# A change to a kernel

A Trainium2 kernel in Tile for eight cores. Each change is traced through the code before it is run; then its result is given, and at the end why.

## The inputs

From the reference program:

~~~python
kernel_name = 'mk_conv_attn_hybrid_d2_conv_nchw256_r2_dcbaa4'
~~~

The reference program's inputs, by name, type and shape, before any split over the cores:

~~~text
x: bfloat16 [4, 128, 32, 32]
L0_conv_Wq: bfloat16 [16, 128]
L0_conv_bq: bfloat16 [16]
L0_conv_Wk: bfloat16 [16, 128]
L0_conv_bk: bfloat16 [16]
L0_conv_Wv: bfloat16 [128, 128]
L0_conv_bv: bfloat16 [128]
L0_conv_gamma: bfloat16 [1]
L1_attn_qkv_w: bfloat16 [128, 2048]
L1_attn_qkv_b: bfloat16 [2048]
L1_attn_lunchbox: bfloat16 [128, 32]
L1_attn_proj_w: bfloat16 [1024, 128]
L1_attn_proj_b: bfloat16 [128]
L1_ffn_router_w: bfloat16 [8, 128]
L1_ffn_w1: bfloat16 [8, 341, 128]
L1_ffn_w2: bfloat16 [8, 128, 341]
L1_ffn_w3: bfloat16 [8, 341, 128]
~~~

## The kernel

This version passes the check below.

~~~python
import concourse.bass as bass
import concourse.tile as tile
from concourse import mybir
from concourse.masks import make_identity
from concourse.replica_groups import get_cc_xor_peer_info
BF = mybir.dt.bfloat16
F32 = mybir.dt.float32
AF = mybir.ActivationFunctionType
OP = mybir.AluOpType
AX = mybir.AxisListType
ET = mybir.EngineType
NE = 8
NH = 341
OFF = (0, 128, 213)
CUT = (0, 256, 384, 512)
OUT = ((0,), (1, 2))
def input_shard_spec():
    return {"x": (("core_a", "core_b"), None, None, None)}
def _popcount(info):
    return bin(info.peer_dma_mask).count("1")
def kernel(tc, ins, outs):
    nc = tc.nc
    out = outs[0][:, :, :, :]
    ins = {k: a[tuple(slice(None) for _ in a.shape)] for k, a in ins.items()}
    with (
        tc.sbuf_pool(name="const", bufs=1) as cp,
        tc.sbuf_pool(name="work", bufs=4) as wp,
        tc.manual_schedule(),
    ):
        _body(tc, nc, ins, out, cp, wp)
def _body(tc, nc, ins, out, cp, wp):
    def sb(name, shape, dt=BF):
        return cp.tile(shape, dt, name=name)
    def route(arm, to_rank):
        return get_cc_xor_peer_info(arm.logical, (arm.logical % 8) ^ to_rank, node_id_4=arm.node_id_4)
    def flat(a):
        return a.rearrange("p a b -> p (a b)")
    ps1 = tc.psum_pool(name="ps1", bufs=1)
    pp = ps1.__enter__()
    S = [pp.tile([128, 2, 512], F32, name=f"S{k}") for k in range(3)]
    K = [pp.tile([128, 512], F32, name=f"K{k}") for k in range(2)]
    KB = [k[:].bitcast(BF) for k in K]
    SB = [flat(k[:]).bitcast(BF) for k in S]
    xs = sb("xs", [128, 2, 512])
    ident = sb("ident", [128, 128])
    perm = sb("perm", [128, 128])
    wqk = sb("wqk", [16, 2, 128])
    bqc = sb("bqc", [16, 1])
    wv = sb("wv", [128, 128])
    gam = sb("gam", [128, 1])
    bvr = sb("bvr", [1, 128])
    pbr = sb("pbr", [1, 128])
    pbb = sb("pbb", [128, 128])
    tpb = [sb(f"tpb{i}", [128, 128], F32) for i in range(2)]
    tph = sb("tph", [128, 2, 128])
    qkvw = sb("qkvw", [128, 2, 512])
    brow = sb("brow", [8, 128])
    lb = sb("lb", [128, 32])
    pw = sb("pw", [128, 8, 128])
    rw = sb("rw", [8, 128])
    w1t = sb("w1t", [128, 2656])
    w3t = sb("w3t", [128, 2656])
    wtl = sb("wtl", [128, 2, 128])
    wtt = sb("wtt", [128, 2, 128])
    w2t = sb("w2t", [128, 3, 1024])
    ones = sb("ones", [1, 128])
    junk = sb("junk", [128, 512])
    eps5 = sb("eps5", [128, 1], F32)
    permf = sb("permf", [128, 128], F32)
    xin = ins["x"][0].rearrange("c h w -> c (h w)")
    nc.sync.dma_start(out=wqk[:, 1, :], in_=ins["L0_conv_Wk"])
    for arm in tc.SwitchCoreId([ET.SP], n=128):
        s = arm.logical % 2
        nc.sync.dma_start(out=xs[:, 0, :], in_=xin[:, 512 * s:512 * (s + 1)])
        nc.sync.dma_start(out=xs[:, 1, :], in_=xin[:, 512 * (1 - s):512 * (2 - s)])
    nc.scalar.dma_start(out=wqk[:, 0, :], in_=ins["L0_conv_Wq"])
    nc.scalar.dma_start(out=wv[:], in_=ins["L0_conv_Wv"])
    nc.scalar.preload_act_table_set("natural_log_exp_and_others")
    nc.scalar.dma_start(out=rw[:], in_=ins["L1_ffn_router_w"])
    nc.scalar.dma_start(out=lb[:], in_=ins["L1_attn_lunchbox"])
    nc.vector.memset(junk[:], 0.0)
    nc.vector.memset(ones[:], 1.0)
    nc.vector.memset(eps5[:], 1e-5)
    lno = [sb(f"lno{k}", [128, 258]) for k in range(2)]
    for k in range(2):
        nc.vector.memset(lno[k][:, 256:258], 0.0)
    make_identity(nc, ident[:])
    nc.gpsimd.dma_start(out=bqc[:], in_=ins["L0_conv_bq"].unsqueeze(1))
    nc.gpsimd.dma_start(out=gam[:], in_=ins["L0_conv_gamma"].unsqueeze(0).to_broadcast([128, 1]))
    nc.gpsimd.dma_start(out=bvr[:], in_=ins["L0_conv_bv"].unsqueeze(0))
    nc.gpsimd.dma_start(out=pbr[:], in_=ins["L1_attn_proj_b"].unsqueeze(0))
    for arm in tc.SwitchCoreId([ET.Pool], n=128):
        s = arm.logical % 2
        for qv in range(2):
            lo = 1024 * qv + 512 * s
            nc.gpsimd.dma_start(out=qkvw[:, qv, :], in_=ins["L1_attn_qkv_w"][:, lo:lo + 512])
            nc.gpsimd.dma_start(
                out=brow[4 * qv:4 * qv + 4, :],
                in_=ins["L1_attn_qkv_b"][lo:lo + 512].rearrange("(h d) -> h d", h=4),
            )
        for hf in range(2):
            nc.gpsimd.tensor_copy(
                out=perm[:, 64 * hf:64 * hf + 64], in_=ident[:, 64 * (hf ^ s):64 * (hf ^ s) + 64]
            )
    nc.gpsimd.tensor_copy(out=permf[:], in_=perm[:])
    nc.gpsimd.dma_start(out=pbb[:], in_=ins["L1_attn_proj_b"].unsqueeze(0).to_broadcast([128, 128]))
    w1f = ins["L1_ffn_w1"].rearrange("e h c -> (e h) c")
    w3f = ins["L1_ffn_w3"].rearrange("e h c -> (e h) c")
    w2f = ins["L1_ffn_w2"].rearrange("e c h -> (e c) h")
    for j in range(3):
        nc.sync.dma_start_transpose(out=w2t[:, j, :], in_=w2f[:, OFF[j]:OFF[j] + 128])
    nc.sync.dma_start_transpose(out=w1t[:], in_=w1f[0:2656, :])
    nc.sync.dma_start_transpose(out=w3t[:], in_=w3f[0:2656, :])
    nc.sync.dma_start(out=pw[:], in_=ins["L1_attn_proj_w"].rearrange("(j d) c -> d j c", j=8))
    nc.sync.dma_start(out=wtl[:, 0, :], in_=w1f[2600:2728, :])
    nc.sync.dma_start(out=wtl[:, 1, :], in_=w3f[2600:2728, :])
    lnp = [sb(f"lnp{k}", [128, 258]) for k in range(2)]
    NP = len(CUT) - 1
    ya = [sb(f"ya{g}", [128, 8, CUT[o[-1] + 1] - CUT[o[0]]]) for g, o in enumerate(OUT)]
    yo = [sb(f"yo{g}", [128, CUT[o[-1] + 1] - CUT[o[0]]]) for g, o in enumerate(OUT)]
    ccx = tc.collective(
        replica_groups=[list(range(8))], shared_outs=[lnp[0][:], lnp[1][:]] + [y[:] for y in ya], sems=2 + NP
    )
    cc = ccx.__enter__()
    def warm(n, ps, cols=128):
        for _ in range(n):
            nc.tensor.matmul(ps[:, 0:cols], junk[:, 0:128], junk[:, 0:cols], start=True, stop=True)
    a_sb = sb("a_sb", [128, 128])
    b_sb = sb("b_sb", [128, 1], F32)
    u = sb("u", [128, 512])
    wvt = sb("wvt", [128, 128])
    vt = sb("vt", [128, 8, 128])
    gamf = sb("gamf", [128, 1], F32)
    xres = sb("xres", [128, 512])
    warm(4, S[1][:, 1, :], 512)
    warm(2, S[1][:, 1, :])
    nc.tensor.matmul(S[2][:, 0, 0:128], wqk[:, 0, :], wqk[:, 1, :], start=True, stop=True)
    nc.vector.tensor_scalar(out=a_sb[:], in0=S[2][:, 0, 0:128], scalar1=0.25, scalar2=None, op0=OP.mult)
    warm(4, S[1][:, 1, :])
    nc.tensor.matmul(K[0][:, 0:1], wqk[:, 1, :], bqc[:], start=True, stop=True)
    nc.vector.tensor_scalar(out=b_sb[:], in0=K[0][:, 0:1], scalar1=0.25, scalar2=None, op0=OP.mult)
    nc.tensor.matmul(S[1][:, 0, 0:128], a_sb[:], xs[:, 0, 0:128], start=True, stop=True)
    nc.tensor.matmul(S[2][:, 0, 0:384], a_sb[:], xs[:, 0, 128:512], start=True, stop=True)
    nc.tensor.transpose(KB[1][:, 0:128], wv[:], ident[:])
    warm(2, S[0][:, 1, :])
    nc.vector.tensor_scalar(out=u[:, 0:128], in0=S[1][:, 0, 0:128], scalar1=b_sb[:], scalar2=None, op0=OP.add)
    nc.scalar.activation(out=u[:, 128:512], in_=S[2][:, 0, 0:384], func=AF.Identity, bias=b_sb[:])
    nc.vector.tensor_copy(out=wvt[:], in_=KB[1][:, 0:128])
    nc.vector.tensor_copy(out=gamf[:], in_=gam[:])
    rs = sb("rs", [128, 4], F32)
    nmax = sb("nmax", [128, 4], F32)
    rr = sb("rr", [128, 4], F32)
    t = sb("t", [128, 4, 128], F32)
    lnt = sb("lnt", [128, 4, 128])
    mv = sb("mv", [128, 4, 2], F32)
    st = sb("st", [128, 4, 6], F32)
    lv = sb("lv", [128, 4], F32)
    rstd = sb("rstd", [128, 4], F32)
    mv2 = sb("mv2", [128, 4, 2], F32)
    st2 = sb("st2", [128, 4, 6], F32)
    lv2 = sb("lv2", [128, 4], F32)
    rstd2 = sb("rstd2", [128, 4], F32)
    p = [sb(f"p{i}", [128, 1024]) for i in range(4)]
    pt = [sb(f"pt{i}", [128, 8, 128]) for i in range(4)]
    lsum = sb("lsum", [128, 1], F32)
    lsc = sb("lsc", [128, 1], F32)
    nmr = sb("nmr", [128, 4], F32)
    def scores(i):
        for b in range(2):
            nc.tensor.matmul(S[i % 3][:, b, :], u[:, 128 * i:128 * i + 128], xs[:, b, :], start=True, stop=True)
    def rowmax(i):
        nc.vector.tensor_reduce(
            out=nmax[:, i:i + 1], in_=flat(S[i % 3][:]), axis=AX.X, op=OP.max, negate=True
        )
    def expo(i):
        nc.scalar.activation(
            out=p[i][:], in_=flat(S[i % 3][:]), func=AF.Exp, bias=nmax[:, i:i + 1], accum_out=rs[:, i:i + 1]
        )
    def values(half):
        nc.tensor.matmul(
            K[1 - half][:], ones[:], bvr[:].unsqueeze(1).to_broadcast([1, 4, 128]), start=True, stop=False,
            skip_group_check=True,
        )
        for m in range(4):
            nc.tensor.matmul(
                K[1 - half][:, 128 * m:128 * m + 128], xs[:, half, 128 * m:128 * m + 128], wvt[:], start=False,
                stop=m == 3, skip_group_check=True,
            )
    def values_out(half):
        nc.scalar.activation(
            out=flat(vt[:, 4 * half:4 * half + 4, :]), in_=K[1 - half][:], func=AF.Copy, scale=gamf[:]
        )
    def ptrans(i, m0, m1, ps):
        for m in range(m0, m1):
            nc.tensor.transpose(ps[:, 128 * (m - m0):128 * (m - m0) + 128], p[i][:, 128 * m:128 * m + 128], ident[:])
    def pcopy(i, m0, m1, ps, eng):
        eng(out=flat(pt[i][:, m0:m1, :]), in_=ps[:, 0:128 * (m1 - m0)])
    def o_slot(i):
        return K[i % 2][:, 0:128]
    def attend(i):
        for m in range(8):
            nc.tensor.matmul(o_slot(i), pt[i][:, m, :], vt[:, m, :], start=m == 0, stop=m == 7)
    def recip(i):
        nc.vector.reciprocal(out=rr[:, i:i + 1], in_=rs[:, i:i + 1])
    def t_out(i):
        nc.vector.scalar_tensor_tensor(
            out=t[:, i, :], in0=o_slot(i), scalar=rr[:, i:i + 1], in1=xres[:, 128 * i:128 * i + 128],
            op0=OP.mult, op1=OP.add,
        )
    def bn(src, i, st, mv):
        nc.vector.bn_stats(out=st[:, i, :], in_=src[:, i, :])
    def ag(i, st, mv):
        nc.vector.bn_aggr(out=mv[:, i, :], in_=st[:, i, :])
    def root(i, mv, lv, rstd, n=1):
        j = i + n
        nc.scalar.activation(out=lv[:, i:j], in_=mv[:, i:j, 1], func=AF.Ln, bias=eps5[:])
        nc.scalar.activation(out=rstd[:, i:j], in_=lv[:, i:j], func=AF.Exp, scale=-0.5)
    def norm(dst, src, i, mv, rstd):
        nc.vector.tensor_scalar(
            out=dst[:, i, :], in0=src[:, i, :], scalar1=mv[:, i, 0:1], scalar2=rstd[:, i:i + 1],
            op0=OP.subtract, op1=OP.mult,
        )
    def norm_act(dst, src, i, mv, rstd):
        nc.scalar.activation(
            out=dst[:, i, :], in_=src[:, i, :], func=AF.Identity, scale=rstd[:, i:i + 1], bias=nmr[:, i:i + 1]
        )
    def shift(i, mv, rstd, n=1):
        nc.vector.scalar_tensor_tensor(
            out=nmr[:, i:i + n], in0=mv[:, i:i + n, 0], scalar=-1.0, in1=rstd[:, i:i + n], op0=OP.mult, op1=OP.mult
        )
    def lntrans(k):
        for q in range(2):
            nc.tensor.transpose(BB[2 * k][:, 128 * q:128 * q + 128], lnt[:, 2 * k + q, :], ident[:])
    def lnout(k):
        with nc.allow_low_precision(reason="the sum is an operand of a bf16 matmul"):
            nc.scalar.activation(
                out=lno[k][:, 0:256], in_=BB[2 * k][:, 0:256], func=AF.Copy, accum_out=lno[k][:, 256:257]
            )
    scores(0)
    values(0)
    scores(1)
    values(1)
    scores(2)
    rowmax(0)
    values_out(0)
    expo(0)
    rowmax(1)
    values_out(1)
    expo(1)
    scores(3)
    rowmax(2)
    ptrans(0, 0, 8, KB[1])
    for i in range(4):
        nc.tensor.transpose(KB[0][:, 128 * i:128 * i + 128], xs[:, 0, 128 * i:128 * i + 128], ident[:])
    expo(2)
    rowmax(3)
    expo(3)
    nc.vector.tensor_copy(out=xres[:], in_=KB[0][:, 0:512])
    ptrans(1, 0, 8, SB[1])
    pcopy(0, 0, 8, KB[1], nc.vector.tensor_copy)
    pcopy(1, 0, 8, SB[1], nc.vector.tensor_copy)
    ptrans(2, 0, 4, SB[2])
    ptrans(2, 4, 8, SB[2][:, 1024:2048])
    attend(0)
    pcopy(2, 0, 4, SB[2], nc.vector.tensor_copy)
    pcopy(2, 4, 8, SB[2][:, 1024:2048], nc.scalar.copy)
    nc.vector.reciprocal(out=rr[:], in_=rs[:])
    t_out(0)
    attend(1)
    ptrans(3, 0, 4, SB[0])
    ptrans(3, 4, 8, SB[1])
    pcopy(3, 0, 4, SB[0], nc.scalar.copy)
    nc.vector.tensor_reduce(out=lsum[:], in_=lb[:], axis=AX.X, op=OP.add)
    bn(t, 0, st, mv)
    t_out(1)
    pcopy(3, 4, 8, SB[1], nc.vector.tensor_copy)
    attend(2)
    attend(3)
    bn(t, 1, st, mv)
    ag(0, st, mv)
    t_out(2)
    ag(1, st, mv)
    root(0, mv, lv, rstd, 2)
    bn(t, 2, st, mv)
    t_out(3)
    ag(2, st, mv)
    root(2, mv, lv, rstd)
    bn(t, 3, st, mv)
    nc.vector.tensor_scalar(out=lsc[:], in0=lsum[:], scalar1=128.0 ** -0.5, scalar2=None, op0=OP.mult)
    ag(3, st, mv)
    norm(lnt, t, 0, mv, rstd)
    norm(lnt, t, 1, mv, rstd)
    root(3, mv, lv, rstd)
    norm(lnt, t, 2, mv, rstd)
    norm(lnt, t, 3, mv, rstd)
    ps1.__exit__(None, None, None)
    ps2 = tc.psum_pool(name="ps2", bufs=1, reuse_waits="tile")
    pq = ps2.__enter__()
    B = [pq.tile([128, 512], F32, name=f"B{k}") for k in range(8)]
    BB = [k[:].bitcast(BF) for k in B]
    nc.tensor.matmul(B[5][:, 0:8], brow[:], ident[0:8, 0:8], start=True, stop=True)
    nc.tensor.matmul(B[5][:, 8:16], rw[:], ident[0:8, 0:8], start=True, stop=True)
    def m_slot(h):
        return B[(6, 7, 4, 5)[h]][:, 0:128]
    def mix_start(h):
        if h < 2:
            nc.tensor.matmul(m_slot(h), ones[:], pbr[:], start=True, stop=False)
            nc.tensor.matmul(m_slot(h), permf[:], t[:, h, :], start=False, stop=False)
        elif h == 2:
            nc.tensor.matmul(m_slot(h), permf[:], tpb[0][:], start=True, stop=False)
        else:
            for p in range(2):
                nc.tensor.matmul(m_slot(h), perm[:], tph[:, p, :], start=p == 0, stop=False)
    for i in range(2):
        nc.gpsimd.tensor_tensor(out=tpb[i][:], in0=t[:, 2 + i, :], in1=pbb[:], op=OP.add)
    nc.gpsimd.tensor_copy(out=tph[:, 0, :], in_=tpb[1][:])
    nc.gpsimd.tensor_tensor(out=tph[:, 1, :], in0=tpb[1][:], in1=tph[:, 0, :], op=OP.subtract)
    mix_start(0)
    mix_start(1)
    mix_start(2)
    def proj_sum(j0, j1):
        for j in range(j0, j1):
            nc.tensor.matmul(B[5][:, 128:256], ident[:], pw[:, j, :], start=j == 0, stop=j == 7)
    proj_sum(0, 5)
    lntrans(0)
    proj_sum(5, 8)
    lnout(0)
    if True:
        def send():
            for arm in tc.SwitchCoreId([ET.Pool], n=128):
                r = route(arm, (arm.logical % 8) ^ 1)
                for k in range(2):
                    cc.remote_dma(
                        lnp[k][:], lno[k][:], remote_sem=cc.sems[k], pid=r.peer_pid,
                        routing_id=r.peer_routing_id, dma_engine_mask=r.peer_dma_mask,
                    )
        def receive(k):
            for arm in tc.SwitchCoreId([ET.Pool], n=128):
                r = route(arm, (arm.logical % 8) ^ 1)
                cc.wait_inc(cc.sems[k], _popcount(r), acquire=[lnp[k][:]])
        v = sb("v", [128, 4, 2, 2, 256])
        rwt = sb("rwt", [128, 8])
        bvh = sb("bvh", [128, 4], F32)
        bql = sb("bql", [128, 4], F32)
        g = sb("g", [128, 4], F32)
        qs = sb("qs", [128, 1])
        bvg = sb("bvg", [128, 4])
        pws = sb("pws", [128, 128])
        def vbank(sl, k, b):
            return B[((1, 3), (0, 2), (1, 3), (0, 2))[2 * sl + k][b]]
        def vproj(sl, k, heads=range(4)):
            src = (lno, lnp)[sl][k]
            for h in heads:
                nc.tensor.matmul(
                    vbank(sl, k, h // 2)[:, 256 * (h % 2):256 * (h % 2) + 256], qkvw[:, 1, 128 * h:128 * h + 128],
                    src[:, 0:256], start=True, stop=True,
                )
        def vout(sl, k, b, eng):
            eng(
                out=v[:, 2 * b:2 * b + 2, sl, k, :],
                in_=vbank(sl, k, b)[:, 0:512].rearrange("p (h n) -> p h n", h=2),
            )
        def qproj(src, i):
            for h in range(4):
                nc.tensor.matmul(
                    B[5][:, 16 + h:17 + h], qkvw[:, 0, 128 * h:128 * h + 128], src,
                    start=i + h == 0, stop=i == 2, skip_group_check=True,
                )
        for w in range(2):
            nc.tensor.transpose(BB[5][:, 512 + 128 * w:640 + 128 * w], wtl[:, w, :], ident[:])
        nc.vector.tensor_copy(out=flat(wtt[:]), in_=BB[5][:, 512:768])
        lntrans(1)
        lnout(1)
        send()
        vproj(0, 0)
        vout(0, 0, 0, nc.scalar.copy)
        nc.vector.tensor_copy(out=bvh[:], in_=B[5][:, 4:8])
        nc.vector.tensor_copy(out=rwt[:], in_=B[5][:, 8:16])
        nc.vector.tensor_scalar(
            out=bql[:], in0=B[5][:, 0:4], scalar1=lsc[:], scalar2=1024.0, op0=OP.mult, op1=OP.mult
        )
        nc.vector.tensor_copy(out=pws[:], in_=B[5][:, 128:256])
        with nc.allow_low_precision(reason="the sum is an operand of a bf16 matmul"):
            nc.vector.tensor_tensor(out=qs[:], in0=lno[0][:, 256:257], in1=lno[1][:, 256:257], op=OP.add)
        vout(0, 0, 1, nc.vector.tensor_copy)
        vproj(0, 1)
        qproj(qs[:], 0)
        vout(0, 1, 0, nc.scalar.copy)
        vout(0, 1, 1, nc.vector.tensor_copy)
        receive(0)
        qproj(lnp[0][:, 256:257], 1)
        vproj(1, 0, (0, 1))
        vout(1, 0, 0, nc.scalar.copy)
        receive(1)
        qproj(lnp[1][:, 256:257], 2)
        vproj(1, 1, (0, 1))
        vproj(1, 0, (2, 3))
        vproj(1, 1, (2, 3))
        nc.vector.scalar_tensor_tensor(
            out=g[:], in0=B[5][:, 16:20], scalar=lsc[:], in1=bql[:], op0=OP.mult, op1=OP.add
        )
        pg = [sb(f"pg{h}", [128, 8, 128]) for h in range(4)]
        def scale_proj(h, j0=0, j1=8):
            nc.vector.tensor_scalar(
                out=pg[h][:, j0:j1, :], in0=pw[:, j0:j1, :], scalar1=g[:, h:h + 1], scalar2=None, op0=OP.mult
            )
        nc.gpsimd.tensor_tensor(
            out=flat(pg[3][:]), in0=flat(pw[:]), in1=g[:, 3:4].to_broadcast([128, 1024]), op=OP.mult
        )
        nc.gpsimd.memset(w2t[0:43, 2, :], 0.0)
        scale_proj(0, 0, 4)
        scale_proj(0, 4, 8)
        nc.vector.tensor_tensor(out=bvg[:], in0=bvh[:], in1=g[:], op=OP.mult)
        for h in range(2):
            nc.scalar.copy(out=v[:, h, 1, 1, :], in_=vbank(1, 1, 0)[:, 256 * h:256 * h + 256])
        vout(1, 0, 1, nc.scalar.copy)
        scale_proj(1)
        scale_proj(2)
        vout(1, 1, 1, nc.scalar.copy)
        t2b = sb("t2b", [128, 4, 128])
        xn = sb("xn", [128, 4, 128])
        xt = sb("xt", [128, 2, 2, 256])
        def mix(h):
            vh = v[:, h].rearrange("d a b (p j) -> d (a b p) j", j=8)
            for j in range(8):
                nc.tensor.matmul(m_slot(h), vh[:, :, j], pg[h][:, j, :], start=False, stop=False)
            nc.tensor.matmul(
                m_slot(h), bvg[:, h:h + 1].to_broadcast([128, 128]), pws[:], start=False, stop=True
            )
        def stats(h):
            nc.vector.bn_stats(out=st2[:, h, :], in_=m_slot(h))
        def norm2(h):
            nc.vector.tensor_scalar(
                out=xn[:, h, :], in0=m_slot(h), scalar1=mv2[:, h, 0:1], scalar2=rstd2[:, h:h + 1],
                op0=OP.subtract, op1=OP.mult,
            )
        def plain(h):
            nc.scalar.copy(out=t2b[:, h, :], in_=m_slot(h))
        xp = (BB[0], BB[2])
        def xtrans(h):
            for kind, m in ((0, ident), (1, perm)):
                lo = 256 * kind + 128 * (h % 2)
                nc.tensor.transpose(xp[h // 2][:, lo:lo + 128], xn[:, h, :], m[:])
        mix_start(3)
        for h in range(4):
            mix(h)
        stats(0)
        ag(0, st2, mv2)
        root(0, mv2, lv2, rstd2)
        plain(0)
        stats(1)
        ag(1, st2, mv2)
        root(1, mv2, lv2, rstd2)
        plain(1)
        stats(2)
        norm2(0)
        ag(2, st2, mv2)
        root(2, mv2, lv2, rstd2)
        stats(3)
        ag(3, st2, mv2)
        root(3, mv2, lv2, rstd2)
        norm2(1)
        xtrans(0)
        warm(2, B[1], 512)
        norm2(2)
        xtrans(1)
        warm(1, B[1], 512)
        norm2(3)
        nc.scalar.preload_act_table_set("silu_and_others")
        plain(2)
        for kind in range(2):
            nc.vector.tensor_copy(out=xt[:, 0, kind, :], in_=xp[0][:, 256 * kind:256 * kind + 256])
        xtrans(2)
        xtrans(3)
        for kind in range(2):
            nc.vector.tensor_copy(out=xt[:, 1, kind, :], in_=xp[1][:, 256 * kind:256 * kind + 256])
        nc.vector.tensor_copy(out=t2b[:, 3, :], in_=m_slot(3))
        lg = B[3][:, 0:32].rearrange("p (i e) -> p i e", i=4)
        sg = sb("sg", [128, 24, 512])
        hh = sb("hh", [128, 24, 512])
        xe = [sb(f"xe{e}", [128, 512]) for e in range(NE)]
        def wchunk(wt, tail, c):
            e, j = divmod(c, 3)
            if e == NE - 1 and j == 2:
                return wtt[:, tail, :]
            return wt[:, e * NH + OFF[j]:e * NH + OFF[j] + 128]
        def up1_bank(c):
            return B[(0, 1, 2, 7, 3, 4, 0, 1, 2, 7, 3, 4)[c] if c < 12 else (2, 4)[c % 2]]
        def up1_half(c, k):
            nc.tensor.matmul(
                B[k][:, 256 * c:256 * c + 256], wchunk(w1t, 0, c), xt[:, k, 1, :], start=True, stop=True
            )
        def up1(c, mm=True, act=True):
            b = up1_bank(c)
            if mm:
                nc.tensor.matmul(b[:, :], wchunk(w1t, 0, c), xt[:, :, 1, :], start=True, stop=True)
            if act:
                nc.scalar.activation(out=sg[:, c, :], in_=b[:, :], func=AF.Silu)
        HP = (4, 9, 14, 18)
        def up3(c):
            b = B[(5, 0, 1)[c % 3]]
            nc.tensor.matmul(b[:, :], wchunk(w3t, 1, c), xe[c // 3][:], start=True, stop=True)
            if c in HP:
                h3 = wp.tile([128, 512], BF, name="h3")
                nc.scalar.copy(out=h3[:, :], in_=b[:, :])
                nc.gpsimd.tensor_tensor(out=hh[:, c, :], in0=sg[:, c, :], in1=h3[:, :], op=OP.mult)
            else:
                nc.vector.tensor_tensor(out=hh[:, c, :], in0=sg[:, c, :], in1=b[:, :], op=OP.mult)
        def y_ps(a):
            return B[(7, 3, 6)[a]][:, 0:CUT[a + 1] - CUT[a]]
        def residual(a):
            n = CUT[a + 1] - CUT[a]
            for q in range(n // 128):
                nc.tensor.matmul(
                    y_ps(a)[:, 128 * q:128 * q + 128], t2b[:, CUT[a] // 128 + q, :], perm[:], start=q == 0,
                    stop=False, skip_group_check=True,
                )
        def down(c, a):
            e, j = divmod(c, 3)
            nc.tensor.matmul(
                y_ps(a), w2t[:, j, 128 * e:128 * e + 128], hh[:, c, CUT[a]:CUT[a + 1]],
                start=False, stop=c == 23, skip_group_check=True,
            )
        for k in range(2):
            for i in (2 * k, 2 * k + 1):
                nc.tensor.matmul(
                    lg[:, i, :], xt[:, k, 0, 128 * (i % 2):128 * (i % 2) + 128], rwt[:], start=True, stop=True
                )
            for c in range(2):
                up1_half(c, k)
        def silu_half(c, k):
            nc.scalar.activation(
                out=sg[:, c, 256 * k:256 * k + 256], in_=B[k][:, 256 * c:256 * c + 256], func=AF.Silu
            )
        nc.scalar.activation(
            out=sg[:, 0:2, 0:256], in_=B[0][:].rearrange("h (c n) -> h c n", c=2), func=AF.Silu
        )
        silu_half(0, 1)
        m8 = sb("m8", [128, 4, 8], F32)
        for i in range(4):
            nc.vector.max(out=m8[:, i, :], in_=lg[:, i, :])
        ld = sb("ld", [128, 4, 8], F32)
        nc.vector.tensor_tensor(out=ld[:], in0=lg, in1=m8[:, :, 0:1].to_broadcast([128, 4, 8]), op=OP.subtract)
        sel = sb("sel", [128, 4, 8], F32)
        nc.vector.tensor_tensor(out=sel[:], in0=lg, in1=m8[:, :, 1:2].to_broadcast([128, 4, 8]), op=OP.is_ge)
        th = sb("th", [128, 4, 8], F32)
        nc.scalar.activation(out=th[:], in_=ld[:], func=AF.Tanh, scale=0.5)
        silu_half(1, 1)
        up1(2)
        up1(3)
        for c in range(4, 9):
            up1(c, act=False)
        rc = sb("rc", [128, 4, 8], F32)
        se9 = sb("se9", [128, 4, 8], F32)
        nc.vector.tensor_scalar(out=se9[:], in0=sel[:], scalar1=1e-9, scalar2=None, op0=OP.add)
        nc.vector.tensor_scalar(out=rc[:], in0=th[:], scalar1=-1.0, scalar2=1.0, op0=OP.mult, op1=OP.add)
        nc.vector.reciprocal(out=rc[:], in_=rc[:])
        ws = sb("ws", [128, 4, 8], F32)
        qz = sb("qz", [128, 4, 8], F32)
        nc.vector.scalar_tensor_tensor(
            out=qz[:], in0=rc[:], scalar=0.5, in1=se9[:], op0=OP.subtract, op1=OP.mult
        )
        nc.vector.scalar_tensor_tensor(
            out=ws[:], in0=rc[:], scalar=0.5, in1=sel[:], op0=OP.subtract, op1=OP.mult
        )
        zd = sb("zd", [128, 4], F32)
        nc.vector.tensor_reduce(out=zd[:], in_=qz[:], axis=AX.X, op=OP.add)
        nc.vector.reciprocal(out=zd[:], in_=zd[:])
        gtb = sb("gtb", [128, 4, 8])
        nc.vector.tensor_tensor(
            out=gtb[:], in0=ws[:], in1=zd[:].unsqueeze(2).to_broadcast([128, 4, 8]), op=OP.mult
        )
        def gates(e):
            for i in range(4):
                nc.tensor.matmul(
                    B[(6, 4)[e]][:, 128 * i:128 * i + 128], gtb[:, i, e:e + 1].to_broadcast([128, 128]), perm[:],
                    start=True, stop=True,
                )
        def gated(e, k0=0, k1=2):
            nc.vector.tensor_tensor(
                out=xe[e][:, 256 * k0:256 * k1].rearrange("c (a n) -> c a n", n=256), in0=xt[:, k0:k1, 1, :],
                in1=B[(6, 4)[e]][:, 256 * k0:256 * k1].rearrange("c (a n) -> c a n", n=256), op=OP.mult,
            )
        for i in range(4):
            nc.tensor.matmul(B[5][0:8, 128 * i:128 * i + 128], gtb[:, i, :], perm[:], start=True, stop=True)
        gT = sb("gT", [8, 512])
        gates(0)
        gated(0, 0, 1)
        gated(0, 1, 2)
        for c in range(4, 10):
            if c == 6:
                nc.scalar.copy(out=gT[:], in_=B[5][0:8, :])
            up1(c, mm=c == 9)
        up1(10, act=False)
        gates(1)
        gated(1)
        gb = [sb(f"gb{e}", [128, 512]) for e in range(NE)]
        for e in range(2, NE):
            nc.sync.dma_start(
                out=gb[e][:], in_=gT[e:e + 1, :].unsqueeze(1).to_broadcast([1, 128, 512])
            )
        def spread(e):
            nc.gpsimd.tensor_tensor(
                out=xe[e][:].rearrange("c (a n) -> c a n", a=2), in0=xt[:, :, 1, :],
                in1=gb[e][:].rearrange("c (a n) -> c a n", a=2), op=OP.mult,
            )
        spread(2)
        spread(3)
        LAG = 8
        EARLY = {3: ((0, 0),), 4: ((0, 1), (1, 0)), 5: ((1, 1), (2, 0)), 6: ((2, 1), (3, 0)), 7: ((3, 1),)}
        nb = 4
        n1 = 12
        residual(2)
        for c in range(24 + LAG):
            if c < 24:
                up3(c)
                if c == 2:
                    up1(11)
                if c in HP:
                    for e in ((4, 5), (6, 7), (), ())[HP.index(c)]:
                        spread(e)
                if c == 0:
                    up1(10, mm=False)
                while n1 < 24 and n1 - 9 < (4 if c in (2, 3) else min(c, 6 + (c - 6) * 10 / 15)):
                    up1(n1)
                    n1 += 1
            for k, a in EARLY.get(c, ()):
                for b in OUT[a]:
                    if k == 0 and b < 2:
                        residual(b)
                    down(k, b)
            if c >= 4 + LAG:
                k = c - LAG
                for _ in range(5 if k == 23 else 0):
                    down(nb, 1)
                    nb += 1
                down({18: 19, 19: 20, 20: 18}.get(k, k), 0)
            if c > 27:
                down(nb, 1)
                nb += 1
        for c in range(nb, 24):
            down(c, 1)
        for c in range(4, 24):
            down(c, 2)
        of = out.rearrange("b c h w -> c b (h w)").rearrange("c b (s n) -> c b s n", s=2)
        for g, pieces in enumerate(OUT):
            for a in pieces:
                lo = CUT[a] - CUT[pieces[0]]
                (nc.vector.tensor_copy if a == 2 else nc.scalar.copy)(
                    out=yo[g][:, lo:lo + CUT[a + 1] - CUT[a]], in_=y_ps(a)
                )
        for arm in tc.SwitchCoreId([ET.Pool, ET.SP], n=128):
            rank = arm.logical % 8
            for g, pieces in enumerate(OUT):
                lo, hi = CUT[pieces[0]], CUT[pieces[-1] + 1]
                if rank:
                    r = route(arm, 0)
                    for a in pieces:
                        cols = slice(CUT[a] - lo, CUT[a + 1] - lo)
                        cc.remote_dma(
                            ya[g][:, rank, cols], yo[g][:, cols], remote_sem=cc.sems[2 + a], pid=r.peer_pid,
                            routing_id=r.peer_routing_id, dma_engine_mask=r.peer_dma_mask,
                        )
                else:
                    total = sum(
                        _popcount(get_cc_xor_peer_info(arm.logical ^ q, q, node_id_4=arm.node_id_4))
                        for q in range(1, 8)
                    )
                    nc.sync.dma_start(out=of[:, 0, 0, lo:hi], in_=yo[g][:])
                    for a in pieces:
                        cc.wait_inc(cc.sems[2 + a], total, acquire=[ya[g][:]])
                    by = ya[g][:].rearrange("c (b s) n -> c b s n", s=2)
                    nc.sync.dma_start(out=of[:, :, 1, lo:hi], in_=by[:, :, 1, :])
                    nc.sync.dma_start(out=of[:, 1:4, 0, lo:hi], in_=by[:, 1:4, 0, :])
        ccx.__exit__(None, None, None)
        ps2.__exit__(None, None, None)
~~~

## The check

Each version is built for the chip and then run in the instruction-level simulator with its race detector on. The run must end, and the outputs must be finite and agree with the reference within bounds. A version can fail by a data race, a semaphore race, a deadlock, NaN or inf, wrong values, a read of memory that it has not written, or a refusal by the build. The simulator fills memory that was never written with NaN and refuses most reads of bytes that still belong to an earlier tile. Tile gives a tile its slot at its first write; tiles of one tag take their slots in the order in which the code first writes them, while other ready work may be reordered; a deadlock over slots is found when the kernel is built. The race detector takes semaphore waits and drains, with what follows from them, as order. Queue order serves between TensorE's matmuls and transposes, except in the row-tile case below; on another engine it does not order a compute instruction's write after an earlier compute instruction's read, whatever the distance. It also counts as data races, when nothing orders them, two engines on one PSUM bank and 32-partition quadrant, reads included; two matmuls from different row tiles of one tiling mode into one bank and quadrant; and two Pool instructions in which different Q7 cores both read or both write the same 16 partitions, the cores being counted from each operand's start partition. A wait on an engine's compute instruction covers its earlier compute instructions. Most reads of SBUF or PSUM bytes last written under another tensor's name are refused, padding included.

## Change 1, to the kernel above

~~~diff
--- before.py
+++ after.py
@@ -44,6 +44,7 @@
     xs = sb("xs", [128, 2, 512])
     ident = sb("ident", [128, 128])
     perm = sb("perm", [128, 128])
+    perm2 = sb("perm2", [128, 128])
     wqk = sb("wqk", [16, 2, 128])
     bqc = sb("bqc", [16, 1])
     wv = sb("wv", [128, 128])
@@ -71,8 +72,11 @@
     nc.sync.dma_start(out=wqk[:, 1, :], in_=ins["L0_conv_Wk"])
     for arm in tc.SwitchCoreId([ET.SP], n=128):
         s = arm.logical % 2
-        nc.sync.dma_start(out=xs[:, 0, :], in_=xin[:, 512 * s:512 * (s + 1)])
-        nc.sync.dma_start(out=xs[:, 1, :], in_=xin[:, 512 * (1 - s):512 * (2 - s)])
+        for o in range(2):
+            nc.sync.dma_start(
+                out=xs[:, o, :].rearrange("c (a n) -> c a n", a=2),
+                in_=xin.rearrange("c (a s n) -> c a s n", a=2, s=2)[:, :, s ^ o, :],
+            )
     nc.scalar.dma_start(out=wqk[:, 0, :], in_=ins["L0_conv_Wq"])
     nc.scalar.dma_start(out=wv[:], in_=ins["L0_conv_Wv"])
     nc.scalar.preload_act_table_set("natural_log_exp_and_others")
@@ -92,16 +96,19 @@
     for arm in tc.SwitchCoreId([ET.Pool], n=128):
         s = arm.logical % 2
         for qv in range(2):
-            lo = 1024 * qv + 512 * s
-            nc.gpsimd.dma_start(out=qkvw[:, qv, :], in_=ins["L1_attn_qkv_w"][:, lo:lo + 512])
+            part = slice(1024 * qv, 1024 * qv + 1024)
             nc.gpsimd.dma_start(
-                out=brow[4 * qv:4 * qv + 4, :],
-                in_=ins["L1_attn_qkv_b"][lo:lo + 512].rearrange("(h d) -> h d", h=4),
-            )
-        for hf in range(2):
-            nc.gpsimd.tensor_copy(
-                out=perm[:, 64 * hf:64 * hf + 64], in_=ident[:, 64 * (hf ^ s):64 * (hf ^ s) + 64]
-            )
+                out=qkvw[:, qv, :].rearrange("c (a n) -> c a n", a=2),
+                in_=ins["L1_attn_qkv_w"][:, part].rearrange("c (a s n) -> c a s n", a=2, s=2)[:, :, s, :],
+            )
+            nc.gpsimd.dma_start(
+                out=brow[4 * qv:4 * qv + 4, :].rearrange("(a h) d -> a h d", a=2),
+                in_=ins["L1_attn_qkv_b"][part].rearrange("(a s h d) -> s a h d", a=2, s=2, h=2)[s],
+            )
+        for m, k in enumerate((s, 2 + s, 1 - s, 3 - s)):
+            km, kk = slice(32 * m, 32 * m + 32), slice(32 * k, 32 * k + 32)
+            nc.gpsimd.tensor_copy(out=perm[:, km], in_=ident[:, kk])
+            nc.gpsimd.tensor_copy(out=perm2[:, kk], in_=ident[:, km])
     nc.gpsimd.tensor_copy(out=permf[:], in_=perm[:])
     nc.gpsimd.dma_start(out=pbb[:], in_=ins["L1_attn_proj_b"].unsqueeze(0).to_broadcast([128, 128]))
     w1f = ins["L1_ffn_w1"].rearrange("e h c -> (e h) c")
@@ -117,7 +124,6 @@
     lnp = [sb(f"lnp{k}", [128, 258]) for k in range(2)]
     NP = len(CUT) - 1
     ya = [sb(f"ya{g}", [128, 8, CUT[o[-1] + 1] - CUT[o[0]]]) for g, o in enumerate(OUT)]
-    yo = [sb(f"yo{g}", [128, CUT[o[-1] + 1] - CUT[o[0]]]) for g, o in enumerate(OUT)]
     ccx = tc.collective(
         replica_groups=[list(range(8))], shared_outs=[lnp[0][:], lnp[1][:]] + [y[:] for y in ya], sems=2 + NP
     )
@@ -438,7 +444,7 @@
             nc.scalar.copy(out=t2b[:, h, :], in_=m_slot(h))
         xp = (BB[0], BB[2])
         def xtrans(h):
-            for kind, m in ((0, ident), (1, perm)):
+            for kind, m in ((0, ident), (1, perm2)):
                 lo = 256 * kind + 128 * (h % 2)
                 nc.tensor.transpose(xp[h // 2][:, lo:lo + 128], xn[:, h, :], m[:])
         mix_start(3)
@@ -512,7 +518,7 @@
             n = CUT[a + 1] - CUT[a]
             for q in range(n // 128):
                 nc.tensor.matmul(
-                    y_ps(a)[:, 128 * q:128 * q + 128], t2b[:, CUT[a] // 128 + q, :], perm[:], start=q == 0,
+                    y_ps(a)[:, 128 * q:128 * q + 128], t2b[:, CUT[a] // 128 + q, :], perm2[:], start=q == 0,
                     stop=False, skip_group_check=True,
                 )
         def down(c, a):
@@ -573,7 +579,7 @@
         def gates(e):
             for i in range(4):
                 nc.tensor.matmul(
-                    B[(6, 4)[e]][:, 128 * i:128 * i + 128], gtb[:, i, e:e + 1].to_broadcast([128, 128]), perm[:],
+                    B[(6, 4)[e]][:, 128 * i:128 * i + 128], gtb[:, i, e:e + 1].to_broadcast([128, 128]), perm2[:],
                     start=True, stop=True,
                 )
         def gated(e, k0=0, k1=2):
@@ -582,7 +588,7 @@
                 in1=B[(6, 4)[e]][:, 256 * k0:256 * k1].rearrange("c (a n) -> c a n", n=256), op=OP.mult,
             )
         for i in range(4):
-            nc.tensor.matmul(B[5][0:8, 128 * i:128 * i + 128], gtb[:, i, :], perm[:], start=True, stop=True)
+            nc.tensor.matmul(B[5][0:8, 128 * i:128 * i + 128], gtb[:, i, :], perm2[:], start=True, stop=True)
         gT = sb("gT", [8, 512])
         gates(0)
         gated(0, 0, 1)
@@ -642,12 +648,12 @@
             down(c, 1)
         for c in range(4, 24):
             down(c, 2)
-        of = out.rearrange("b c h w -> c b (h w)").rearrange("c b (s n) -> c b s n", s=2)
+        of = out.rearrange("b c h w -> c b (h w)")
         for g, pieces in enumerate(OUT):
             for a in pieces:
                 lo = CUT[a] - CUT[pieces[0]]
                 (nc.vector.tensor_copy if a == 2 else nc.scalar.copy)(
-                    out=yo[g][:, lo:lo + CUT[a + 1] - CUT[a]], in_=y_ps(a)
+                    out=ya[g][:, 0, lo:lo + CUT[a + 1] - CUT[a]], in_=y_ps(a)
                 )
         for arm in tc.SwitchCoreId([ET.Pool, ET.SP], n=128):
             rank = arm.logical % 8
@@ -658,7 +664,7 @@
                     for a in pieces:
                         cols = slice(CUT[a] - lo, CUT[a + 1] - lo)
                         cc.remote_dma(
-                            ya[g][:, rank, cols], yo[g][:, cols], remote_sem=cc.sems[2 + a], pid=r.peer_pid,
+                            ya[g][:, rank, cols], ya[g][:, 0, cols], remote_sem=cc.sems[2 + a], pid=r.peer_pid,
                             routing_id=r.peer_routing_id, dma_engine_mask=r.peer_dma_mask,
                         )
                 else:
@@ -666,11 +672,10 @@
                         _popcount(get_cc_xor_peer_info(arm.logical ^ q, q, node_id_4=arm.node_id_4))
                         for q in range(1, 8)
                     )
-                    nc.sync.dma_start(out=of[:, 0, 0, lo:hi], in_=yo[g][:])
                     for a in pieces:
                         cc.wait_inc(cc.sems[2 + a], total, acquire=[ya[g][:]])
-                    by = ya[g][:].rearrange("c (b s) n -> c b s n", s=2)
-                    nc.sync.dma_start(out=of[:, :, 1, lo:hi], in_=by[:, :, 1, :])
-                    nc.sync.dma_start(out=of[:, 1:4, 0, lo:hi], in_=by[:, 1:4, 0, :])
+                    nc.sync.dma_start(
+                        out=of[:, :, 2 * lo:2 * hi], in_=ya[g][:].rearrange("c (b s) n -> c b (s n)", s=2)
+                    )
         ccx.__exit__(None, None, None)
         ps2.__exit__(None, None, None)
~~~

### Trace

1. The hunks, in the diff's order.
 - `perm2`: a new bf16 [128,128] constant tile.
 - `xs` loads: two SP DMAs per arm, now with pixel index (a s n), n = 256.
 - Pool arm: `qkvw` and `brow` loads use (a s n) and (a s h d); `perm` is built from four 32-column blocks, and `perm2` beside it.
 - `yo` is removed.
 - `xtrans`, `residual`, `gates` and the `gT` matmuls take `perm2`.
 - `of` loses its s split.
 - The final copies write `ya[g][:, 0, ...]`, and `remote_dma` reads that.
 - Rank 0: three output DMAs per g become one.

2. Pixels. `xin.rearrange("c (a s n) -> c a s n", a=2, s=2)[:, :, s ^ o, :]` has shape (128, 2, 256), and the destination `xs[:, o, :]` split by a=2 has the same. For s=0, o=0 it takes pixels 0..255 and 512..767. For o=1 it takes 256..511 and 768..1023. Partition stays dim 0 on the SBUF side, and the steps of a and n stay inside one row. Local column 256a+n is thus pixel 512a+256s+n. Keys and values in the first layer both follow `xs` order: scores use `xs[:, b, :]`, and `values(half)` uses `xs[:, half, ...]`. The softmax sum does not depend on key order. Closed.

3. Heads. In `mix`, `v[:, h].rearrange("d a b (p j) -> d (a b p) j", j=8)` makes row r = 64·sl + 32·k + p, with pixel n = 8p+j. Output token tile H comes from head H, so a core must own the heads whose numbers equal its token tiles. Local tile i = 2a+q starts at pixel 512a+256s+128q, which is global tile 4a+2s+q. The weight slice takes columns 512a+256s+n, so its local head 2a+q is global head 4a+2s+q. For s=1 the tiles are 2,3,6,7 and the heads 2,3,6,7. They agree.

4. Bias rows. The source `rearrange("(a s h d) -> s a h d", a=2, s=2, h=2)[s]` gives (2,2,128), head 4a+2s+h, which goes to `brow` row 4qv+2a+h. That matches the weights in value. The destination is `brow[4 * qv:4 * qv + 4, :].rearrange("(a h) d -> a h d", a=2)`: dims [2 rows, 2], [1 row, 2], [1, 128]. Does the second dim step a whole partition? Yes. The Trainium skill's DMA page warns that an SBUF-side pattern whose non-leading dim steps partitions builds but mis-addresses, because the DGE takes the partition from dim 0 alone.
 If the instruction carried the three dims as written, rows 4qv and 4qv+2 would be written, and 4qv+1 and 4qv+3 would never be; `nc.tensor.matmul(B[5][:, 0:8], brow[:], ...)` would then read unwritten bytes. The page's example `(k p) f -> p k f` reorders and cannot be folded. Here the order is kept: 2·row with count 2 over row with count 2 is exactly row with count 4, a plain four-partition walk. Once those two dims are joined, the pattern is the same [row, 4], [1, 128] as in the passing code. The lowering is not printed. This stays open as a real risk.

5. The permutation. An own row block (sl=0, k) holds pixels 512k+256s+n, so pixel//8 = 64k+32s+p; the peer block has 1-s in place of s. Row block m = 2·sl+k is therefore token block 2k+(s^sl): (s, 2+s, 1-s, 3-s), the enumerated tuple. For s=1 this is (1,3,0,2). `perm[:, km] = ident[:, kk]` sets perm[32k+i, 32m+i]=1. `mix_start` uses it as lhsT, so out[m] = t[k(m)]: correct. `perm2[:, kk] = ident[:, km]` is its transpose.

6. Uses of `perm2`. All four map rows in m order back to tokens: `xtrans` kind 1 computes xn.T @ M and needs M[32m+i, 32k+i]=1, which is `perm2`. `gates`, `gT` and `residual` have m rows on the contraction and tokens on the columns: `perm2` again. Is any use left that needs the inverse but still takes `perm`? The remaining uses are `permf` and `mix_start(3)`, both token to row. Kind 0 stays with `ident`, giving router rows in m order, as `gtb` is used. The old matrix was symmetric and the new one is not (s=0 happens to be symmetric, s=1 is not); the skill gives out = in.T @ identity for the transpose, so the orientation holds.

7. The Pool copies. Over m = 0..3, kk visits all four blocks, so all 128 columns of both matrices are written, before `permf` and the PE reads. Each copy starts at partition 0, so every core stays on its own 16 partitions. Operands are SBUF bf16, legal on Pool.

8. Other order-dependent code. `qs` and the `lnp` column sums add over all pixels, whatever their order. `lnp[k]` receives the peer's `lno[k]`, the same k, which is what step 5 assumes. `pw` splits by j, unchanged.

9. Output columns. y column 256a+n is pixel 512a+256s+n. For g=0, lo=0 and hi=256, the target is pixels 0..511 and the source (s n) is s=0 then s=1: pixels 0..255, then 256..511. For g=1 it is pixels 512..1023. Shapes are (128,4,512) on both sides. Rank is 2b+s, so `(b s)` is right, and s and n are adjacent in `ya`, so they merge.

10. The shared `ya` slot 0. ACT writes pieces 0 and 1 and DVE piece 2, in disjoint columns. Could a peer's write hit them? `remote_dma` targets `ya[g][:, rank, cols]` with rank 1..7 and route to rank 0 only, so slot 0 is never a remote destination. On ranks 1..7 the source is local slot 0, just written under the same name, and Tile tracks that read after write.

11. Rank 0's read. The DMA reads slots 0..7. Slots 1..7 are covered by `wait_inc(..., total, acquire=[ya[g][:]])`, run for both pieces when g=1. Slot 0 is covered by the tracked copies: the acquire touches the same tile after the copy in program order, and the DMA follows both. Does dropping `yo`'s DMA lose a wait? It carried only the copy-to-DMA order, now carried by `ya`. Semaphores and counts do not change: three piece semaphores, seven peers each.

12. Space. `perm2` adds 256 B per partition and removing `yo` returns 1024 B. No growth.

13. Weighing. Values, permutations, heads and output layout agree for s=0 and s=1. The semaphores are untouched. The riskiest new access is the `brow` destination of step 4, which could leave two rows per half unwritten if it reaches the DGE unfolded; its two outer dims form one uniform four-partition run, which is what speaks for it. The second risk is `ya` slot 0, closed by remote ranks being 1..7. The forecast is a pass, with unwritten `brow` rows as the likeliest failure.

Verdict before the run: it passes the check (chance of passing: 66 in 100).

### Result

The version read memory that it had not written, or went out of bounds.

~~~text
concourse.bass_interp.WorkerFailure: Worker process crashed during simulation: 1 (exit code 1), 2 (exit code 1), 3 (exit code 1), 4 (exit code 1), 5 (exit code 1), 6 (exit code 1), 7 (exit code 1), 8 (exit code 1)
Worker 1 raised ValueError: brow_125: access pattern [[256, 2], [1, 256]] at element offset 0, with 2-byte elements, spans bytes [0, 512) of each partition, counted from the tensor's first byte there, but the tensor's bytes there are [0, 256). On trn2 a run past the end does not wrap into the next partition: it lands on whatever is allocated after the tensor in the same one. Keep the access inside the tensor, or allocate one tensor that covers the whole range
(The other workers' errors are in this exception's `raised`, and on stderr.)
~~~

## Trying a fix

Step 4 found it: the split `brow` destination steps whole partitions. The message's `[256, 2]` is `a`, two 128-element rows apart; `[1, 256]` is `h` joined with `d`. That run spans 512 bytes where a row has 256. Each `a` needs its own two-row DMA.

~~~diff
--- before.py
+++ after.py
@@ -102,8 +102,10 @@
                 in_=ins["L1_attn_qkv_w"][:, part].rearrange("c (a s n) -> c a s n", a=2, s=2)[:, :, s, :],
             )
-            nc.gpsimd.dma_start(
-                out=brow[4 * qv:4 * qv + 4, :].rearrange("(a h) d -> a h d", a=2),
-                in_=ins["L1_attn_qkv_b"][part].rearrange("(a s h d) -> s a h d", a=2, s=2, h=2)[s],
-            )
+            for a in range(2):
+                lo = 1024 * qv + 512 * a + 256 * s
+                nc.gpsimd.dma_start(
+                    out=brow[4 * qv + 2 * a:4 * qv + 2 * a + 2, :],
+                    in_=ins["L1_attn_qkv_b"][lo:lo + 256].rearrange("(h d) -> h d", h=2),
+                )
         for m, k in enumerate((s, 2 + s, 1 - s, 3 - s)):
             km, kk = slice(32 * m, 32 * m + 32), slice(32 * k, 32 * k + 32)
~~~

Each DMA now writes two whole `brow` rows with the partition as its only outer dimension, and the four together write all eight rows. The source start 1024qv + 512a + 256s gives head 4a + 2s + h, as the weights have it. The `xs`, `qkvw` and output patterns split only within a partition. Two more Pool DMAs per core need no space. A fault hidden until now is likeliest in the local writes to shared `ya` slot 0. Chance of passing: 70 in 100.

The patched version passed the check.

The run confirms that `brow` loaded two rows at a time passes the whole check, with the change's permutations, output order and `ya` slot 0 in place; it was not run on a chip. The patch cures the fault and gives up only the single bias load per half. "Each `a` needs its own two-row DMA" is too strong: any load that keeps the partition in dim 0 alone would serve.

## Why change 1 failed

The rule that decides the case is on the Trainium skill's DMA and SBUF pages: an SBUF operand takes its partitions from dim 0 alone, and every later dim runs along the partition. Before the change, `brow[4 * qv:4 * qv + 4, :]` was filled from `"(h d) -> h d"`, one row per partition, so no later dim stepped a row.

By the DMA page a chip would be harmed: the second half of each run lands in whatever follows `brow` in the partition, and rows 4qv+1 and 4qv+3 are never loaded. Not run on a chip.

The trace in hindsight. Step 4 went wrong after a good start. It quoted the right line, named the right warning and traced which rows would be missed. It then leaned on "a plain four-partition walk", supposing that the two outer dims would be joined into [row, 4]. Nothing printed promises that join. The step set the page's example aside because it reorders, but reordering is not a condition of the rule.

The printed line sufficed: after the rearrange, dim 0 is `a` with count 2, and `h` sits behind it with a step of one whole row. Step 13 ranked this as the likeliest failure yet forecast a pass. The symptom given there, unwritten rows read later, comes second: the overrun at the write comes first, and step 4 did not mention it.

The trace named no second fault. Its findings on permutations, output order and slot 0 of `ya` stand in lines that the patched version keeps, and that version passed.

To carry over. When a change rearranges the SBUF side of a DMA, or an engine's SBUF or PSUM operand, check that the split leaves every partition step in dim 0. A split of the partition rows into two dims, each with a count above one, breaks the rule even when the order of rows is unchanged. Only a DMA destination walked through a DGE shape register is exempt.
